# A change to a kernel

A Trainium2 kernel in Tile for eight cores. Each change is traced through the code before it is run; then its result is given, and at the end why.

## The inputs

From the reference program:

~~~python
kernel_name = 'mk_metaformer_d1_conv_nchw512_r2_ff7dfa'
~~~

The reference program's inputs, by name, type and shape, before any split over the cores:

~~~text
x: bfloat16 [4, 256, 32, 32]
L0_conv_gn_gamma: bfloat16 [256]
L0_conv_gn_beta: bfloat16 [256]
L0_conv_qkv_w: bfloat16 [768, 256, 16]
L0_conv_qkv_b: bfloat16 [768]
L0_conv_proj_w: bfloat16 [256, 256, 5]
L0_conv_proj_b: bfloat16 [256]
~~~

## The kernel

This version passes the check below. Parts that the changes do not touch are left out, as marked.

~~~python
from contextlib import ExitStack
from itertools import chain
import concourse.bass as bass
import concourse.tile as tile
from concourse import mybir
from concourse.libnrt import PhysicalAddress, logical_to_physical_core_id, get_dma_mask_from_physical
BF = mybir.dt.bfloat16
F32 = mybir.dt.float32
I32 = mybir.dt.int32
ALU = mybir.AluOpType
ACTF = mybir.ActivationFunctionType
AX = mybir.AxisListType
# ... lines 13 to 25 left out
def _phys(arm, rank):
    base = arm.logical - arm.logical % 8
    return logical_to_physical_core_id(base + rank, arm.node_id_4, trn_type="TRN2")
def _pick(mask, taken, n):
    got = [e for e in range(16) if (mask >> e) & 1 and not (taken >> e) & 1][:n]
    assert len(got) == n
    return sum(1 << e for e in got)
def kernel(tc, ins, outs):
# ... lines 34 to 42 left out
    V, S, P, T, Y = nc.vector, nc.scalar, nc.gpsimd, nc.tensor, nc.sync
    xf = x4[:, :, :, :].rearrange("b c h w -> b c (h w)")
    with (
        tc.sbuf_pool(name="const", bufs=1) as cp,
        tc.sbuf_pool(name="wts", bufs=1) as wp,
        tc.sbuf_pool(name="work", bufs=2) as kp,
        tc.sbuf_pool(name="shared", bufs=1) as sp,
        tc.psum_pool(name="ps", bufs=1) as pp,
    ):
        S.preload_act_table_set("natural_log_exp_and_others")
        x_sb = []
        for b in range(2):
            xt = cp.tile([128, 2, 1024], BF, name=f"x{b}")
            x_sb.append(xt)
        def load_x(b):
            for ct in range(2):
                Y.dma_start(out=x_sb[b][:, ct, :], in_=xf[b, ct * 128:(ct + 1) * 128, :])
        load_x(0)
        wn = wp.tile([128, 256, 16], BF, name="wn")
        for ch in range(2):
            Y.dma_start(out=wn[:, ch * 128:(ch + 1) * 128, :], in_=qkv_w[0:128, ch * 128:(ch + 1) * 128, :])
        gb = cp.tile([128, 2, 2], BF, name="gb")
        Y.dma_start(out=gb[:, 0, :], in_=gam[:].rearrange("(t p) -> p t", p=128))
        Y.dma_start(out=gb[:, 1, :], in_=bet[:].rearrange("(t p) -> p t", p=128))
        wvn = wp.tile([128, 128, 16], BF, name="wvn")
        for ct in range(2):
            Y.dma_start(out=wvn[ct * 64:(ct + 1) * 64, :, :], in_=qkv_w[128:192, ct * 128:(ct + 1) * 128, :])
        load_x(1)
        qb16 = cp.tile([128, 2], BF, name="qb16")
        P.memset(qb16[:], 0.0)
        Y.dma_start(out=qb16[:, 0:1], in_=qkv_b[0:128].rearrange("(p o) -> p o", o=1))
        Y.dma_start(out=qb16[0:64, 1:2], in_=qkv_b[128:192].rearrange("(p o) -> p o", o=1))
        pn = wp.tile([128, 2, 256, 5], BF, name="pn")
        for ot in range(2):
            Y.dma_start(out=pn[:, ot], in_=pw_d[ot * 128:(ot + 1) * 128, :, :])
        pb16 = cp.tile([128, 256], BF, name="pb16")
# ... lines 79 to 88 stand in the diff
        P.memset(gind[:], 1.0)
        P.affine_select(out=gind[:], in_=gind[:], compare_op=ALU.is_ge, fill=0.0, base=0,
                        pattern=[[-8, 16]], channel_multiplier=1)
        P.affine_select(out=gind[:], in_=gind[:], compare_op=ALU.is_ge, fill=0.0, base=7,
                        pattern=[[8, 16]], channel_multiplier=-1)
        eps_t = cp.tile([128, 2], F32, name="eps_t")
        P.memset(eps_t[:, 0:1], 1e-5)
        P.memset(eps_t[:, 1:2], 1e-6)
        ident = cp.tile([128, 128], BF, name="ident")
        P.memset(ident[:], 0.0)
        P.affine_select(out=ident[:], in_=ident[:], compare_op=ALU.not_equal, fill=1.0, base=0,
                        pattern=[[-1, 128]], channel_multiplier=1)
        eights = cp.tile([128, 32], BF, name="eights")
        P.memset(eights[:], 8.0)
        co_t = []
        for b in range(2):
            c = cp.tile([128, 8, 6], BF, name=f"co{b}")
            P.memset(c[:, :, 4], 0.0)
            co_t.append(c)
        exp_g = cp.tile([32, 256], F32, name="exp_g")
        P.memset(exp_g[:], 1.0)
        P.affine_select(out=exp_g[:], in_=exp_g[:], compare_op=ALU.is_ge, fill=0.0, base=0,
                        pattern=[[1, 256]], channel_multiplier=-8)
        P.affine_select(out=exp_g[:], in_=exp_g[:], compare_op=ALU.is_ge, fill=0.0, base=7,
                        pattern=[[-1, 256]], channel_multiplier=8)
        Z, QK, KZ, VT, HB = [], [], [], [], []
        for b in range(2):
            z = cp.tile([128, 4, 2, L], BF, name=f"z{b}")
            P.memset(z[:, :, :, 0:2], 0.0)
            P.memset(z[:, :, :, 257:260], 0.0)
            Z.append(z)
        gbf = cp.tile([128, 2, 2], F32, name="gbf")
        qbf = cp.tile([128, 2], F32, name="qbf")
# ... lines 122 to 128 stand in the diff
            qk = cp.tile([128, 1024], BF, name=f"qk{b}")
            kz = cp.tile([128, 1024], BF, name=f"kz{b}")
            QK.append(qk)
# ... lines 132 to 149 stand in the diff
        P.affine_select(out=iab[:, 1], in_=iab[:, 1], compare_op=ALU.not_equal, fill=1.0, base=-64,
                        pattern=[[-1, 64]], channel_multiplier=1)
        ci = cp.tile([128, 5, 16], I32, name="ci")
        P.iota(ci[:, 0], pattern=[[-255, 16]], base=4096, channel_multiplier=0)
        P.iota(ci[:, 1], pattern=[[-240, 16]], base=4096, channel_multiplier=0)
        P.iota(ci[:, 2], pattern=[[-255, 16]], base=4096, channel_multiplier=0)
# ... lines 156 to 162 stand in the diff
        P.memset(mask[:, 1:2], 240)
        P.memset(mask[:, 2:3], 15)
        P.tensor_copy(out=gbf[:], in_=gb[:])
        def clear():
# ... lines 167 to 174 stand in the diff
        def wq_tr(ct, b1):
            ps = pp.tile([128, 8, 128], BF, name="wtr", tag="cv", bufs=4)
            for b0 in range(2):
                for j in range(4):
                    k = 4 * j + 2 * b1 + b0
                    T.transpose(ps[:, b0 * 4 + j, :], wn[:, ct * 128:(ct + 1) * 128, k], ident[:])
            return ps
        def wq_ev(ct, b1, ps, eng):
            dst = wqk[:, ct, 6 * b1:6 * b1 + 3:2].rearrange("p i j o -> p i (j o)")
            sv = ps[:].rearrange("p (i j) o -> p i (j o)", i=2)
            if eng is S:
                S.copy(out=dst, in_=sv)
            else:
                V.tensor_copy(out=dst, in_=sv)
        def wq_comb(ct):
            w = wqk[:, ct].rearrange("p i j o -> p i (j o)")
            V.tensor_tensor(out=w[:, 1:8:6], in0=w[:, 0:7:6], in1=w[:, 2:9:6], op=ALU.add)
            V.tensor_tensor(out=w[:, 4], in0=w[:, 1], in1=w[:, 7], op=ALU.add)
        def wq_comb_p(ct, o, a, c, E=P):
            w = wqk[:, ct].rearrange("p i j o -> p i (j o)")
            E.tensor_tensor(out=w[:, o], in0=w[:, a], in1=w[:, c], op=ALU.add)
        def weights_v():
            for b1 in range(2):
                ps = pp.tile([128, 8, 128], BF, name="wvt", tag="s", bufs=2)
                for b0 in range(2):
                    for sl in range(4):
                        j = (sl // 2) + 2 * (sl % 2)
                        k = 4 * j + 2 * b1 + b0
                        T.transpose(ps[:, b0 * 4 + sl, :], wvn[:, :, k], ident[:])
                for b0 in range(2):
                    i = 6 * b1 + 2 * b0
                    dst = wv[:, :, i].rearrange("p t j (h o) -> p t (j h) o", h=2)
                    sv = ps[:, b0 * 4:b0 * 4 + 4].rearrange("p s (t o) -> p t s o", t=2)
                    S.copy(out=dst, in_=sv)
                yield
            for ct in range(2):
                w = wv[:, ct].rearrange("p i j o -> p i (j o)")
                V.tensor_tensor(out=w[:, 1:8:6], in0=w[:, 0:7:6], in1=w[:, 2:9:6], op=ALU.add)
                V.tensor_tensor(out=w[:, 3:6], in0=w[:, 0:3], in1=w[:, 6:9], op=ALU.add)
        def weights_p():
            for ct in range(2):
                for k0 in (0, 4):
                    ks = list(range(k0, min(k0 + 4, 5)))
                    ps = pp.tile([128, 8, 128], BF, name="wpt", tag="s", bufs=2)
                    for i, k in enumerate(ks):
                        for ot in range(2):
                            T.transpose(ps[:, i * 2 + ot, :], pn[:, ot, ct * 128:(ct + 1) * 128, k], ident[:])
                    n = len(ks)
                    S.copy(out=pT[:, ct, k0:k0 + n, :].rearrange("p k o -> p (k o)"),
                           in_=ps[:, 0:2 * n].rearrange("p a o -> p (a o)"))
                    yield
        def norm(b):
            xs = x_sb[b]
            xsq = kp.tile([128, 2, 1024], BF, name="xsq", tag="xsq", bufs=2)
            for ct in range(2):
                if b == 1 and ct == 1:
                    yield 0
                    S.activation(out=xsq[:, ct], in_=xs[:, ct], func=ACTF.Square)
                else:
                    E = V if b == 0 else P
                    E.tensor_tensor(out=xsq[:, ct], in0=xs[:, ct], in1=xs[:, ct], op=ALU.mult)
            yield 0
            pss = pp.tile([128, 2, 8], F32, name="pss", tag="av", bufs=1)
            for q, sr in ((0, xs), (1, xsq)):
                for j in range(8):
                    for ct in range(2):
                        T.matmul(pss[:, q, j:j + 1], lhsT=sr[:, ct, j * 128:(j + 1) * 128], rhs=ones[:],
                                 start=ct == 0, stop=ct == 1)
            yield 1
            pst = pp.tile([128, 8, 4, 16], F32, name="pst", tag="ptr", bufs=1)
            for q, sr in ((0, xs), (1, xsq)):
                for j in range(8):
                    for ct in range(2):
                        T.matmul(pst[:, j, 2 * q + ct, :], lhsT=sr[:, ct, j * 128:(j + 1) * 128], rhs=gind[:],
                                 start=True, stop=True)
            me = kp.tile([128, 8], F32, name="me", tag="me")
            V.tensor_scalar(out=me[:], in0=pss[:, 0], scalar1=1.0 / 256, scalar2=None, op0=ALU.mult)
            var = kp.tile([128, 8], F32, name="var", tag="var")
            V.scalar_tensor_tensor(out=var[:], in0=pss[:, 0], scalar=-1.0, in1=me[:], op0=ALU.mult, op1=ALU.mult)
            V.tensor_tensor(out=var[:], in0=pss[:, 1], in1=var[:], op=ALU.add)
            r = kp.tile([128, 8], F32, name="r", tag="r")
            S.activation(out=r[:], in_=var[:], func=ACTF.Ln, bias=eps_t[:, 1:2], scale=1.0 / 256)
            S.activation(out=r[:], in_=r[:], func=ACTF.Exp, scale=-0.5)
            gs = kp.tile([128, 8, 4, 16], BF, name="gs", tag="gs")
            S.copy(out=gs[:], in_=pst[:])
            yield 2
            co = co_t[b]
            V.tensor_copy(out=co[:, :, 0], in_=r[:])
            V.scalar_tensor_tensor(out=co[:, :, 2], in0=me[:], scalar=-1.0, in1=r[:], op0=ALU.mult, op1=ALU.mult)
            yield 3
# ... lines 265 to 267 left out
            def pg_mm():
                pg = pp.tile([32, 2], F32, name="pg", tag="av", bufs=1)
                PG.append(pg)
                n = 0
                for j in range(8):
                    for lhsT, c in ((gs[:, j, 0:2, :].rearrange("p t g -> p (t g)"), 0), (eights[:], 2),
                                    (gs[:, j, 2:4, :].rearrange("p t g -> p (t g)"), 4)):
                        T.matmul(pg[:], lhsT=lhsT, rhs=co[:, j, c:c + 2], start=n == 0, stop=n == 23)
                        n += 1
            def uhalf(hf, q):
                sl = slice(hf * 512, hf * 512 + 512)
                V.tensor_tensor(out=u[:, :, sl], in0=(u if q else xs)[:, :, sl],
                                in1=rb[:, q, sl].unsqueeze(1).to_broadcast([128, 2, 512]),
                                op=ALU.add if q else ALU.mult)
            for hf in range(2):
                for q in range(2):
                    prb = pp.tile([128, 512], F32, name="prb", tag="s", bufs=2)
                    for jj in range(4):
                        j = hf * 4 + jj
                        T.matmul(prb[:, jj * 128:(jj + 1) * 128], lhsT=co[:, j, 2 * q:2 * q + 1].to_broadcast([128, 128]),
                                 rhs=ident[:], start=True, stop=True)
                    S.copy(out=rb[:, q, hf * 512:(hf + 1) * 512], in_=prb[:])
                if hf == 0:
                    nmr = kp.tile([128, 8], F32, name="nmr", tag="nmr")
                    V.scalar_tensor_tensor(out=nmr[:], in0=me[:], scalar=-1.0, in1=r[:], op0=ALU.mult, op1=ALU.mult)
                    V.tensor_tensor(out=co[:, :, 5], in0=r[:], in1=r[:], op=ALU.mult)
                    V.tensor_tensor(out=co[:, :, 3], in0=nmr[:], in1=nmr[:], op=ALU.mult)
                    V.scalar_tensor_tensor(out=co[:, :, 1], in0=nmr[:], scalar=2.0, in1=r[:], op0=ALU.mult, op1=ALU.mult)
                    yield 4
                    pg_mm()
                    yield 5
            yield 6
            gm = kp.tile([32, 2], F32, name="gm", tag="gm")
            V.tensor_scalar(out=gm[:], in0=PG[0][:], scalar1=1.0 / 8192, scalar2=None, op0=ALU.mult)
            uhalf(0, 0)
            gv = kp.tile([32, 1], F32, name="gv", tag="gv")
            V.tensor_tensor(out=gv[:], in0=gm[:, 0:1], in1=gm[:, 0:1], op=ALU.mult)
            uhalf(0, 1)
            V.tensor_tensor(out=gv[:], in0=gm[:, 1:2], in1=gv[:], op=ALU.subtract)
            S.activation(out=gv[:], in_=gv[:], func=ACTF.Ln, bias=eps_t[0:32, 0:1])
            S.activation(out=gm[:, 1:2], in_=gv[:], func=ACTF.Exp, scale=-0.5)
            yield 7
            pe = pp.tile([128, 2, 2], F32, name="pe", tag="av", bufs=1)
            for ct in range(2):
                T.matmul(pe[:, ct, :], lhsT=exp_g[:, ct * 128:(ct + 1) * 128], rhs=gm[:], start=True, stop=True)
# ... lines 313 to 320 left out
            for ct in range(2):
                uv = u[:, ct].rearrange("p (n f) -> p f n", f=4)
                na = 2 if b == 0 else 3
                S.activation(out=z[:, 0:na, ct, 2:258], in_=uv[:, 1:1 + na], func=ACTF.Identity,
                             scale=ad[:, 0, ct:ct + 1], bias=ad[:, 1, ct:ct + 1])
# ... lines 326 to 332 left out
        def pre(b):
# ... lines 334 to 339 left out
            def sh(a):
# ... lines 341 to 358 left out
        def conv_qk(b):
            O = {}
            for i0 in (0, 1, 2):
# ... lines 362 to 367 left out
                for n1, (i1, dst) in enumerate(order):
                    i = 3 * i1 + i0
                    n = 0
                    for ct in range(2):
                        for j in range(4):
                            T.matmul(dst, lhsT=wqk[:, ct, i, j, :], rhs=G[b][i][:, ct, j:j + 256],
                                     start=n == 0, stop=n == 7)
                            n += 1
                    if i1 == 1:
                        if i0 == 1:
                            S.activation(out=s1[:], in_=m1[:], func=ACTF.Identity, bias=qbf[:, 0:1])
                        else:
                            S.copy(out=s1[:], in_=m1[:])
                    if n1 != 2:
                        yield
                o = kp.tile([128, 2, 256], F32, name=f"o{i0}", tag=f"o{i0}", bufs=1)
                V.tensor_tensor(out=o[:], in0=mA[:], in1=s1[:].unsqueeze(1).to_broadcast([128, 2, 256]), op=ALU.add)
                O[i0] = o
                if i0 != 0:
                    a0 = i0 - 1
                    for half, dstt, E in ((0, QK[b], V), (1, KZ[b], V)):
                        ps = slice(half * 64, half * 64 + 64)
                        dv = dstt[0:64, :].rearrange("p (n a c) -> p c a n", a=2, c=2)[:, a0]
                        E.tensor_tensor(out=dv, in0=O[2 * a0][ps], in1=O[1][ps], op=ALU.add)
                yield
        VAB = {}
        def conv_v(b):
# ... lines 395 to 397 left out
            for i0 in (1, 0, 2):
                mt = {}
                for i1 in (1, 0, 2):
                    i = 3 * i1 + i0
                    mt[i1] = pp.tile([128, NV], F32, name=f"mv{i1}", tag="cv", bufs=4)
                    n = 0
                    for ct in range(2):
                        for j in range(2):
                            T.matmul(mt[i1][:], lhsT=wv[:, ct, i, j, :], rhs=G[b][i][:, ct, j:j + NV],
                                     start=n == 0, stop=n == 3)
                            n += 1
                    if i1 == 1:
                        s1 = kp.tile([128, NV], F32, name="s1v", tag="s1", bufs=2)
                        o = kp.tile([128, 2, NV], F32, name=f"ov{i0}", tag=f"o{i0}", bufs=1)
                        O[i0] = o
                        if i0 == 1:
                            S.activation(out=s1[:], in_=mt[1][:], func=ACTF.Identity, bias=qbf[:, 1:2])
                        else:
                            S.copy(out=s1[:], in_=mt[1][:])
                    else:
                        V.tensor_tensor(out=o[:, i1 // 2], in0=mt[i1][:], in1=s1[:], op=ALU.add)
                    if i1 != 2:
                        yield
                if i0 != 1:
                    a0 = 0 if i0 == 0 else 1
                    dv = vab[:].rearrange("p (n a c) -> p c a n", a=2, c=2)[:, a0]
                    V.tensor_tensor(out=dv, in0=o[:], in1=O[1][:], op=ALU.add)
                yield
        SQ = {}
        def squares(b, a0):
# ... lines 428 to 430 left out
            for q, a in ((0, QK[b]), (1, KZ[b])):
                o = SQ[b][:, q].rearrange("p (n a c) -> p c a n", a=2, c=2)[:, a0]
                i = a[:].rearrange("p (n a c) -> p c a n", a=2, c=2)[:, a0]
                if a0 == 0:
                    P.tensor_tensor(out=o, in0=i, in1=i, op=ALU.mult)
                else:
                    S.activation(out=o, in_=i, func=ACTF.Square)
        mxn = cp.tile([128, 2, 2], BF, name="mxn")
        flag = cp.tile([1, 1], I32, name="flag")
        def bound1(b):
            pn2 = pp.tile([128, 2, 8], F32, name="pn2", tag="av", bufs=1)
            for q in range(2):
                for j in range(8):
                    T.matmul(pn2[:, q, j:j + 1], lhsT=SQ[b][:, q, j * 128:(j + 1) * 128], rhs=ones[:],
                             start=True, stop=True)
            V.tensor_reduce(out=mxn[:, b], in_=pn2[:], axis=AX.X, op=ALU.max)
        def bound2():
            pr = pp.tile([1, 4, 128], F32, name="pr", tag="av", bufs=1)
            for i in range(4):
                T.matmul(pr[:, i, :], lhsT=mxn[:, i // 2, i % 2:i % 2 + 1], rhs=ident[:], start=True, stop=True)
# ... lines 451 to 453 left out
            V.tensor_tensor(out=m2[:], in0=m4[:, :, 0], in1=m4[:, :, 1], op=ALU.mult)
            m1 = kp.tile([1, 1], F32, name="mm", tag="mm")
            V.tensor_tensor(out=m1[:], in0=m2[:, 0:1], in1=m2[:, 1:2], op=ALU.max)
            V.tensor_scalar(out=flag[:], in0=m1[:], scalar1=SAFE, scalar2=None, op0=ALU.is_gt)
        def true_max():
            f = nc.values_load(flag[0:1, 0:1], engines=[PEE, DVEE], min_val=0, max_val=1,
                               skip_runtime_bounds_check_because="a comparison writes 0 or 1")
            with tc.If(f > 0):
                for b in range(2):
                    mh = kp.tile([128, 8, 2], F32, name="mh", tag="mh", bufs=1)
                    for t in range(8):
                        for h in range(2):
                            ps = pp.tile([128, 512], F32, name="fs", tag="s", bufs=2)
                            T.matmul(ps[:], lhsT=QK[b][:, t * 128:(t + 1) * 128], rhs=KZ[b][:, h * 512:(h + 1) * 512],
                                     start=True, stop=True)
                            V.tensor_reduce(out=mh[:, t, h:h + 1], in_=ps[:], axis=AX.X, op=ALU.max)
                    mb = kp.tile([128, 8], BF, name="mb", tag="mb", bufs=1)
                    V.tensor_reduce(out=mb[:], in_=mh[:], axis=AX.X, op=ALU.max)
                    for h in range(2):
                        pm = pp.tile([128, 512], F32, name="pm", tag="s", bufs=2)
                        for t in range(4):
                            V.tensor_copy(out=lsel[:, 64:65], in_=mb[:, h * 4 + t:h * 4 + t + 1])
                            T.matmul(pm[:, t * 128:(t + 1) * 128], lhsT=lsel[:], rhs=ident[:], start=True, stop=True)
                        V.tensor_scalar(out=QK[b][64:65, h * 512:(h + 1) * 512], in0=pm[64:65, :], scalar1=-1.0,
                                        scalar2=None, op0=ALU.mult)
        def vtrans(b):
            pv = pp.tile([128, 8, 64], F32, name="pv", tag="ptr", bufs=1)
            for s in range(8):
                T.matmul(pv[:, s, :], lhsT=VAB[b][:, s * 128:s * 128 + 128], rhs=iab[:, 0], start=True, stop=False)
                T.matmul(pv[:, s, :], lhsT=VAB[b][:, s * 128 + 8:s * 128 + 136], rhs=iab[:, 1], start=False, stop=True)
            V.tensor_copy(out=VT[b][:, :, 0:64], in_=pv[:])
        PT = {}
        def scores(b, hf):
            pt = kp.tile([128, 8, 512], BF, name="pt", tag="pt", bufs=3)
            PT[b, hf] = pt
            for s in range(8):
                ps = pp.tile([128, 512], F32, name="sc", tag="s", bufs=2)
                T.matmul(ps[:], lhsT=KZ[b][:, s * 128:(s + 1) * 128], rhs=QK[b][:, hf * 512:(hf + 1) * 512],
                         start=True, stop=True)
                S.activation(out=pt[:, s, :], in_=ps[:], func=ACTF.Exp, scale=0.125)
                yield
        def attend(b, hf):
            pt = PT[b, hf]
            pa = pp.tile([128, 4, 65], F32, name="pa", tag="av", bufs=1)
            for t in range(4):
                for s in range(8):
                    T.matmul(pa[:, t, :], lhsT=pt[:, s, t * 128:(t + 1) * 128], rhs=VT[b][:, s, :],
                             start=s == 0, stop=s == 7)
                if t < 3:
                    yield
            rec = kp.tile([128, 4], F32, name="rec", tag="rec")
            V.reciprocal(out=rec[:], in_=pa[:, :, 64])
            ht = kp.tile([128, 4, 64], BF, name="ht", tag="ht")
            V.tensor_tensor(out=ht[:], in0=pa[:, :, 0:64], in1=rec[:].unsqueeze(2).to_broadcast([128, 4, 64]),
                            op=ALU.mult)
            yield
# ... lines 510 to 525 stand in the diff
                V.bn_aggr(out=rr[:, tt, 0:2], in_=bs[:])
            S.activation(out=rr[:, :, 2], in_=rr[:, :, 1], func=ACTF.Ln, bias=eps_t[:, 1:2])
            S.activation(out=rr[:, :, 2], in_=rr[:, :, 2], func=ACTF.Exp, scale=-0.5)
            yield
            V.scalar_tensor_tensor(out=rr[:, :, 3], in0=rr[:, :, 0], scalar=-1.0, in1=rr[:, :, 2],
                                   op0=ALU.mult, op1=ALU.mult)
            V.tensor_scalar(out=rr[:, :, 2], in0=rr[:, :, 2], scalar1=1.0, scalar2=None, op0=ALU.add)
            for tt in range(2):
                V.tensor_scalar(out=res[:, tt], in0=px[:, tt], scalar1=rr[:, tt, 2:3], scalar2=rr[:, tt, 3:4],
                                op0=ALU.mult, op1=ALU.add)
                P.tensor_tensor(out=res[:, tt], in0=res[:, tt], in1=pbf[:], op=ALU.add)
            yield
            hl = kp.tile([128, 2, 2, 256], BF, name="hl", tag="hl")
            RES[b] = hl
            V.tensor_copy(out=hl[:, 0], in_=res[:])
# ... lines 541 to 681 stand in the diff
            def step(g, n=1):
                for _ in range(n):
                    next(g, None)
            def warm(n):
                w = pp.tile([128, 512], F32, name="warm", tag="cv", bufs=4)
                for i in range(n):
                    T.matmul(w[:], lhsT=ident[:], rhs=x_sb[0][:, 0, 0:512], start=True, stop=True)
            n0, n1 = norm(0), norm(1)
            p0, p1 = pre(0), pre(1)
            with tc.manual_schedule(engines={PEE, DVEE, ACTE, POOL}):
# ... lines 692 to 699 left out
                wq_ev(0, 1, w01, S)
# ... lines 701 to 705 left out
                run(n0)
                wq_ev(1, 0, w10, V)
                wq_ev(1, 1, w11, S)
# ... lines 709 to 711 left out
                warm(4)
# ... lines 713 to 720 left out
            with tc.manual_schedule(engines={PEE}), ExitStack() as stack:
                wvg = weights_v()
                c0, c1 = conv_qk(0), conv_qk(1)
                step(c0)
                step(n1, 3)
                run(p0)
                wq_comb_p(0, 5, 2, 8, V)
                wq_comb_p(1, 5, 2, 8, V)
                step(c0, 2)
# ... lines 730 to 737 stand in the diff
                run(c0)
                run(p1)
                wpg = weights_p()
                r0, r1 = resid(0), resid(1)
                squares(0, 0)
                squares(0, 1)
                step(c1)
                step(wvg)
                step(c1)
                step(wvg)
                step(c1)
                step(wvg)
                step(wpg)
                step(c1)
                step(wpg)
                step(c1)
                run(wpg)
                step(c1)
                squares(1, 0)
                step(c1, 2)
                run(c1)
                squares(1, 1)
                bound1(0)
                v0, v1 = conv_v(0), conv_v(1)
                step(v0, 5)
                bound1(1)
# ... lines 764 to 778 stand in the diff
                step(bg)
                step(a0, 2)
                step(bg)
                vtrans(1)
                step(bg)
                run(a0)
                step(bg)
                step(a1, 2)
                step(bg)
                step(a1, 2)
                step(bg)
                step(r0)
                step(bg)
                run(a1)
                send_h(0)
# ... lines 794 to 838 stand in the diff
~~~

## The check

Each version is built for the chip and then run in the instruction-level simulator with its race detector on. The run must end, and the outputs must be finite and agree with the reference within bounds. A version can fail by a data race, a semaphore race, a deadlock, NaN or inf, wrong values, a read of memory that it has not written, or a refusal by the build. The simulator fills memory that was never written with NaN and refuses most reads of bytes that still belong to an earlier tile. Tile gives a tile its slot at its first write; tiles of one tag take their slots in the order in which the code first writes them, while other ready work may be reordered; a deadlock over slots is found when the kernel is built.

## Change 1, to the kernel above

~~~diff
--- before.py
+++ after.py
@@ -79,10 +79,11 @@
         Y.dma_start(out=pb16[:], in_=pb_d[:].rearrange("(o c) -> o c", o=1).to_broadcast([128, 256]))
         pid = Y.partition_id()
         head = pid % 4
-        xq = cp.tile([128, 2, 2, 256], BF, name="xq")
+        xq = cp.tile([128, 2, 2, 2, 128], BF, name="xq")
         for b in range(2):
             for ct in range(2):
-                Y.dma_start(out=xq[:, ct, b, :], in_=xf[b, ct * 128:(ct + 1) * 128, bass.ds(head * 256, 256)])
+                xv = xf[b, ct * 128:(ct + 1) * 128, :].rearrange("c (h t) -> c h t", h=2)
+                Y.dma_start(out=xq[:, ct, b], in_=xv[:, :, bass.ds(head * 128, 128)])
         ones = cp.tile([128, 1], BF, name="ones")
         P.memset(ones[:], 1.0)
         gind = cp.tile([128, 16], BF, name="gind")
@@ -122,7 +123,7 @@
         iab = cp.tile([128, 2, 64], BF, name="iab")
         code = cp.tile([128, 3, 16], F32, name="code")
         mask = cp.tile([128, 3], I32, name="mask")
-        code2 = cp.tile([128, 2, 24], F32, name="code2")
+        code2 = cp.tile([128, 2, 24], I32, name="code2")
         pbf = cp.tile([128, 256], F32, name="pbf")
         lsel = cp.tile([128, 128], BF, name="lsel")
         for b in range(2):
@@ -132,18 +133,17 @@
             KZ.append(kz)
             vt = cp.tile([128, 8, 65], BF, name=f"vt{b}")
             VT.append(vt)
-            hb = cp.tile([64, 1028], BF, name=f"hb{b}")
-            HB.append(hb)
-        hx = [sp.tile([128, 2, 260], BF, name=f"hx{b}") for b in range(2)]
-        gath = sp.tile([128, 2, 2, 8, 256], BF, name="gath")
-        glate = sp.tile([24, 2, 8, 256], BF, name="glate")
+            HB.append([cp.tile([64, 516], BF, name=f"hb{b}{hf}") for hf in range(2)])
+        hx = [[sp.tile([128, 2, 132], BF, name=f"hx{b}{hf}") for hf in range(2)] for b in range(2)]
+        gath = sp.tile([128, 2, 2, 2, 8, 128], BF, name="gath")
+        glate = sp.tile([24, 2, 2, 8, 128], BF, name="glate")
         for b in range(2):
             P.memset(QK[b][64:128, :].bitcast(I32), 0)
             P.memset(KZ[b][64:128, :].bitcast(I32), 0)
             P.memset(KZ[b][64:65, :].bitcast(I32), 0x3F803F80)
             P.memset(VT[b][:, :, 64:65], 1.0)
-            P.memset(HB[b][:, 0:2], 0.0)
-            P.memset(HB[b][:, 1026:1028], 0.0)
+            P.memset(HB[b][0][:, 0:2], 0.0)
+            P.memset(HB[b][1][:, 514:516], 0.0)
         P.memset(iab[:], 0.0)
         P.affine_select(out=iab[:, 0], in_=iab[:, 0], compare_op=ALU.not_equal, fill=1.0, base=0,
                         pattern=[[-1, 64]], channel_multiplier=1)
@@ -156,7 +156,7 @@
         P.iota(ci[:, 3], pattern=[[1, 16]], base=0, channel_multiplier=0)
         P.iota(ci[:, 4], pattern=[[16, 16]], base=0, channel_multiplier=0)
         P.tensor_copy(out=code[:], in_=ci[:, 0:3])
-        P.memset(code2[:], -1.0)
+        P.memset(code2[:], -1)
         P.tensor_copy(out=code2[:, 0, 0:16], in_=ci[:, 3])
         P.tensor_copy(out=code2[:, 1, 8:24], in_=ci[:, 4])
         P.memset(mask[:, 0:1], 15)
@@ -167,8 +167,8 @@
             P.tensor_copy(out=qbf[:], in_=qb16[:])
             P.tensor_copy(out=pbf[:], in_=pb16[:])
             P.memset(lsel[:], 0.0)
-            P.memset(gath[:].rearrange("p b t r f -> p (b t r f)").bitcast(I32), 0)
-            P.memset(glate[:].rearrange("p b r f -> p (b r f)").bitcast(I32), 0)
+            P.memset(gath[:].rearrange("p b c t r f -> p (b c t r f)").bitcast(I32), 0)
+            P.memset(glate[:].rearrange("p b t r f -> p (b t r f)").bitcast(I32), 0)
         wqk = wp.tile([128, 2, 9, 4, 128], BF, name="wqk")
         wv = wp.tile([128, 2, 9, 2, 128], BF, name="wv")
         pT = wp.tile([128, 2, 5, 256], BF, name="pT")
@@ -510,16 +510,39 @@
             ph = pp.tile([64, 512], BF, name="ph", tag="ptr", bufs=1)
             for t in range(4):
                 T.transpose(ph[:, t * 128:(t + 1) * 128], ht[:, t, :], ident[:])
-            V.tensor_copy(out=HB[b][:, 2 + hf * 512:2 + hf * 512 + 512], in_=ph[:])
+            V.tensor_copy(out=HB[b][hf][:, 2:514], in_=ph[:])
+            if hf == 0:
+                V.tensor_copy(out=HB[b][1][:, 0:2], in_=ph[:, 510:512])
+            elif b == 0:
+                V.tensor_copy(out=HB[b][0][:, 514:516], in_=ph[:, 0:2])
+            yield
+        def extra(b):
+            pe2 = pp.tile([128, 8, 2], F32, name="pe2", tag="ptr", bufs=1)
+            for s in range(8):
+                T.matmul(pe2[:, s, :], lhsT=KZ[b][:, s * 128:(s + 1) * 128], rhs=QK[b][:, 512:514], start=True, stop=True)
+            pt2 = kp.tile([128, 8, 2], BF, name="pt2", tag="pt2", bufs=1)
+            S.activation(out=pt2[:], in_=pe2[:], func=ACTF.Exp, scale=0.125)
+            yield
+            pa2 = pp.tile([2, 65], F32, name="pa2", tag="ptr", bufs=1)
+            for s in range(8):
+                T.matmul(pa2[:], lhsT=pt2[:, s, :], rhs=VT[b][:, s, :], start=s == 0, stop=s == 7)
+            rec2 = kp.tile([2, 1], F32, name="rec2", tag="rec2", bufs=1)
+            V.reciprocal(out=rec2[:], in_=pa2[:, 64:65])
+            ht2 = kp.tile([2, 64], BF, name="ht2", tag="ht2", bufs=1)
+            V.tensor_scalar(out=ht2[:], in0=pa2[:, 0:64], scalar1=rec2[:], scalar2=None, op0=ALU.mult)
+            yield
+            ph2 = pp.tile([64, 2], BF, name="ph2", tag="ptr", bufs=1)
+            T.transpose(ph2[:], ht2[:], ident[0:2, 0:2])
+            V.tensor_copy(out=HB[b][0][:, 514:516], in_=ph2[:])
             yield
         RES = {}
         def resid(b):
             res = kp.tile([128, 2, 256], F32, name="res", tag="res", bufs=1)
             rr = kp.tile([128, 2, 4], F32, name="rr", tag="rr")
-            px = pp.tile([128, 2, 256], BF, name="px", tag="ptr", bufs=1)
+            px = pp.tile([128, 2, 256], BF, name="px", tag="cv", bufs=4)
             for tt in range(2):
                 for ct in range(2):
-                    T.transpose(px[:, tt, ct * 128:(ct + 1) * 128], xq[:, ct, b, tt * 128:(tt + 1) * 128], ident[:])
+                    T.transpose(px[:, tt, ct * 128:(ct + 1) * 128], xq[:, ct, b, tt, :], ident[:])
             for tt in range(2):
                 bs = kp.tile([128, 6], F32, name="bs", tag="bs")
                 V.bn_stats(out=bs[:], in_=px[:, tt])
@@ -541,141 +564,157 @@
             V.tensor_tensor(out=hl[:, 1], in0=res[:], in1=hl[:, 0], op=ALU.subtract)
             yield
         PO = {}
-        def proj(b):
-            po = pp.tile([128, 2, 256], F32, name="po", tag="cv", bufs=4)
-            PO[b] = po
-            for tt in range(2):
+        GRP = [(0, (0, 1)), (1, (0,)), (1, (1,))]
+        def proj(g):
+            b, hfs = GRP[g]
+            po = pp.tile([128, len(hfs), 256], F32, name="po", tag="cv", bufs=4)
+            PO[g] = po
+            for tt, hf in enumerate(hfs):
                 for i in range(2):
-                    T.matmul(po[:, tt, :], lhsT=ident[:], rhs=RES[b][:, i, tt, :], start=tt == 0 and i == 0, stop=False,
+                    T.matmul(po[:, tt, :], lhsT=ident[:], rhs=RES[b][:, i, hf, :], start=tt == 0 and i == 0, stop=False,
                              skip_group_check=True)
             yield
-            for tt in range(2):
+            for tt, hf in enumerate(hfs):
                 n = 0
                 for ct in range(2):
                     for k in range(5):
-                        T.matmul(po[:, tt, :], lhsT=hx[b][:, ct, tt * 128 + k:tt * 128 + k + 128], rhs=pT[:, ct, k, :],
+                        T.matmul(po[:, tt, :], lhsT=hx[b][hf][:, ct, k:k + 128], rhs=pT[:, ct, k, :],
                                  start=False, stop=n == 9, skip_group_check=True)
                         n += 1
                     yield
         OG = {}
-        def ffn(b):
-            t = PO[b]
-            bs = kp.tile([128, 2, 6], F32, name="bs2", tag="bs2")
-            mv = kp.tile([128, 2, 2], F32, name="mv2", tag="mv2")
-            rr = kp.tile([128, 2], F32, name="rr2", tag="rr2")
-            for tt in range(2):
+        def ffn(g):
+            b, hfs = GRP[g]
+            N = len(hfs)
+            t = PO[g]
+            def tl(shape, dt, name):
+                return kp.tile(shape, dt, name=name, tag=f"{name}_{N}", bufs=N if N == 1 else 1) if N == 2 else                     kp.tile(shape, dt, name=name, tag=f"{name}_{N}", bufs=2)
+            bs = tl([128, N, 6], F32, "bs2")
+            mv = tl([128, N, 2], F32, "mv2")
+            rr = tl([128, N], F32, "rr2")
+            for tt in range(N):
                 V.bn_stats(out=bs[:, tt], in_=t[:, tt])
-            for tt in range(2):
+            for tt in range(N):
                 V.bn_aggr(out=mv[:, tt], in_=bs[:, tt])
             S.activation(out=rr[:], in_=mv[:, :, 1], func=ACTF.Ln, bias=eps_t[:, 0:1])
             S.activation(out=rr[:], in_=rr[:], func=ACTF.Exp, scale=-0.5)
             yield
-            nr = kp.tile([128, 2, 2], F32, name="nr", tag="nr")
+            nr = tl([128, N, 2], F32, "nr")
+            nn = tl([128, N, 64], F32, "nn")
+            for tt in range(N):
+                V.tensor_scalar(out=nn[:, tt], in0=t[:, tt, 0:64], scalar1=mv[:, tt, 0:1], scalar2=rr[:, tt:tt + 1],
+                                op0=ALU.subtract, op1=ALU.mult)
             V.scalar_tensor_tensor(out=nr[:, :, 1], in0=mv[:, :, 0], scalar=-1.0, in1=rr[:], op0=ALU.mult, op1=ALU.mult)
             V.tensor_scalar(out=nr[:, :, 0], in0=rr[:], scalar1=1.0, scalar2=None, op0=ALU.add)
-            nn = kp.tile([128, 2, 88], F32, name="nn", tag="nn")
-            for tt in range(2):
-                V.tensor_scalar(out=nn[:, tt], in0=t[:, tt, 0:88], scalar1=mv[:, tt, 0:1], scalar2=rr[:, tt:tt + 1],
-                                op0=ALU.subtract, op1=ALU.mult)
-            hp = kp.tile([128, 2, 4], F32, name="hp", tag="hp")
-            fl = kp.tile([128, 2, 2], F32, name="fl", tag="fl")
-            P.tensor_scalar(out=hp[:, :, 0:1], in0=nn[:, :, 0:1], scalar1=0.5, scalar2=None, op0=ALU.is_gt)
+            hp = tl([128, N, 4], I32, "hp")
+            fl = tl([128, N, 2], I32, "fl")
+            P.tensor_scalar(out=hp[:, :, 0:1], in0=nn[:, :, 0:1], scalar1=0.5, scalar2=15.0, op0=ALU.is_gt, op1=ALU.mult)
             P.tensor_scalar(out=hp[:, :, 1:3], in0=nn[:, :, 39:41], scalar1=0.5, scalar2=None, op0=ALU.is_gt)
             P.tensor_tensor(out=fl[:, :, 0], in0=hp[:, :, 0], in1=hp[:, :, 1], op=ALU.mult)
             P.tensor_tensor(out=hp[:, :, 3], in0=hp[:, :, 0], in1=fl[:, :, 0], op=ALU.subtract)
             P.tensor_tensor(out=fl[:, :, 1], in0=hp[:, :, 3], in1=hp[:, :, 2], op=ALU.mult)
             P.tensor_tensor(out=hp[:, :, 3], in0=fl[:, :, 0], in1=fl[:, :, 1], op=ALU.add)
-            P.tensor_scalar(out=hp[:, :, 3], in0=hp[:, :, 3], scalar1=-1024.0, scalar2=1024.0, op0=ALU.mult, op1=ALU.add)
-            c2 = kp.tile([128, 2, 48], F32, name="c2", tag="c2")
-            P.tensor_tensor(out=c2[:], in0=hp[:, :, 3:4].to_broadcast([128, 2, 48]),
-                            in1=code2[:].rearrange("p q i -> p (q i)").unsqueeze(1).to_broadcast([128, 2, 48]), op=ALU.add)
-            hm = kp.tile([128, 2, 3, 16], F32, name="hm", tag="hm")
+            P.tensor_scalar(out=hp[:, :, 3], in0=hp[:, :, 3], scalar1=-64, scalar2=960, op0=ALU.mult, op1=ALU.add)
+            c2 = tl([128, N, 48], I32, "c2")
+            P.tensor_tensor(out=c2[:], in0=hp[:, :, 3:4].to_broadcast([128, N, 48]),
+                            in1=code2[:].rearrange("p q i -> p (q i)").unsqueeze(1).to_broadcast([128, N, 48]), op=ALU.add)
+            hm = tl([128, N, 3, 16], F32, "hm")
             for w in range(3):
-                V.scalar_tensor_tensor(out=hm[:, :, w], in0=nn[:, :, 32 + 8 * w:48 + 8 * w], scalar=0.5,
-                                       in1=code[:, w].unsqueeze(1).to_broadcast([128, 2, 16]),
+                V.scalar_tensor_tensor(out=hm[:, :, w], in0=nn[:, :, 32 + 8 * w:48 + 8 * w] if w < 2 else nn[:, :, 48:64],
+                                       scalar=0.5, in1=code[:, w].unsqueeze(1).to_broadcast([128, N, 16]),
                                        op0=ALU.is_gt, op1=ALU.mult)
-            ix = kp.tile([128, 2, 3], I32, name="ix", tag="ix")
+            ix = tl([128, N, 3], I32, "ix")
             V.tensor_reduce(out=ix[:], in_=hm[:], axis=AX.X, op=ALU.max)
-            V.tensor_tensor(out=ix[:], in0=ix[:], in1=mask[:].unsqueeze(1).to_broadcast([128, 2, 3]), op=ALU.bitwise_and)
-            sh = kp.tile([128, 2, 3], I32, name="sh", tag="sh")
+            rg = tl([128, N, 24], F32, "rg")
+            for tt in range(N):
+                V.tensor_scalar(out=rg[:, tt], in0=t[:, tt, 64:88], scalar1=nr[:, tt, 0:1], scalar2=nr[:, tt, 1:2],
+                                op0=ALU.mult, op1=ALU.add)
+            sh = tl([128, N, 3], I32, "sh")
             V.tensor_tensor(out=sh[:, :, 0], in0=ix[:, :, 0], in1=ix[:, :, 1], op=ALU.bitwise_or)
-            V.tensor_tensor(out=sh[:, :, 1:3], in0=fl[:], in1=ix[:, :, 2:3].to_broadcast([128, 2, 2]), op=ALU.mult)
-            rg = kp.tile([128, 2, 24], F32, name="rg", tag="rg")
-            V.tensor_tensor(out=rg[:], in0=t[:, :, 64:88], in1=nn[:, :, 64:88], op=ALU.add)
+            V.tensor_tensor(out=sh[:, :, 1:3], in0=fl[:], in1=ix[:, :, 2:3].to_broadcast([128, N, 2]), op=ALU.bitwise_and)
             V.tensor_tensor(out=sh[:, :, 0], in0=sh[:, :, 0], in1=sh[:, :, 1], op=ALU.logical_shift_left)
             V.scalar_tensor_tensor(out=sh[:, :, 0], in0=sh[:, :, 0], scalar=255, in1=sh[:, :, 2],
                                    op0=ALU.bitwise_and, op1=ALU.logical_shift_right)
-            ri = kp.tile([128, 2, 2], I32, name="ri", tag="ri")
-            V.tensor_tensor(out=ri[:], in0=sh[:, :, 0:1].to_broadcast([128, 2, 2]),
-                            in1=mask[:, 0:2].unsqueeze(1).to_broadcast([128, 2, 2]), op=ALU.bitwise_and)
-            eq = kp.tile([128, 2, 2, 24], F32, name="eq", tag="eq")
+            ri = tl([128, N, 2], I32, "ri")
+            V.tensor_tensor(out=ri[:], in0=sh[:, :, 0:1].to_broadcast([128, N, 2]),
+                            in1=mask[:, 0:2].unsqueeze(1).to_broadcast([128, N, 2]), op=ALU.bitwise_and)
+            eq = tl([128, N, 2, 24], F32, "eq")
             V.tensor_tensor(out=eq[:], in0=c2[:].rearrange("p t (q i) -> p t q i", q=2),
-                            in1=ri[:].unsqueeze(3).to_broadcast([128, 2, 2, 24]), op=ALU.is_equal)
+                            in1=ri[:].unsqueeze(3).to_broadcast([128, N, 2, 24]), op=ALU.is_equal)
             V.scalar_tensor_tensor(out=rg[:], in0=eq[:, :, 0], scalar=2.0, in1=rg[:], op0=ALU.mult, op1=ALU.add)
-            o24 = kp.tile([128, 2, 24], BF, name="o24", tag="o24")
+            o24 = tl([128, N, 24], BF, "o24")
             V.scalar_tensor_tensor(out=o24[:], in0=eq[:, :, 1], scalar=2.0, in1=rg[:], op0=ALU.mult, op1=ALU.add)
-            o16 = kp.tile([128, 2, 256], BF, name="o16", tag="o16")
-            for tt in range(2):
+            o16 = tl([128, N, 256], BF, "o16")
+            for tt in range(N):
                 S.activation(out=o16[:, tt], in_=t[:, tt], func=ACTF.Identity, scale=nr[:, tt, 0:1],
                              bias=nr[:, tt, 1:2])
-            og = kp.tile([128, 2, 256], BF, name="og", tag="og")
-            ol = kp.tile([24, 256], BF, name="ol", tag="ol")
-            OG[b] = og, ol
-            pf = pp.tile([128, 2, 256], BF, name="pf", tag="ptr", bufs=1)
+            og = tl([128, 2, N, 128], BF, "og")
+            ol = tl([24, N, 128], BF, "ol")
+            OG[g] = og, ol
+            pf = pp.tile([128, 2, N, 128], BF, name="pf", tag="ptr", bufs=1)
             for ct in range(2):
-                for tt in range(2):
-                    T.transpose(pf[:, ct, tt * 128:(tt + 1) * 128], o16[:, tt, ct * 128:(ct + 1) * 128], ident[:])
+                for tt in range(N):
+                    T.transpose(pf[:, ct, tt], o16[:, tt, ct * 128:(ct + 1) * 128], ident[:])
             S.copy(out=og[:], in_=pf[:])
             yield
-            pl = pp.tile([24, 256], BF, name="pl", tag="av", bufs=1)
-            for tt in range(2):
-                T.transpose(pl[:, tt * 128:(tt + 1) * 128], o24[:, tt], ident[:])
+            pl = pp.tile([24, N, 128], BF, name="pl", tag="av", bufs=1)
+            for tt in range(N):
+                T.transpose(pl[:, tt], o24[:, tt], ident[:])
             V.tensor_copy(out=ol[:], in_=pl[:])
             yield
         if True:
-            def send_h(b):
+            def send_h(g):
+                b, hfs = GRP[g]
                 for arm in tc.SwitchCoreId([POOL]):
                     r = arm.logical % 8
                     h = r % 4
                     ps = _phys(arm, r)
                     tr, taken = [], 0
-                    for d in range(4):
-                        pd = _phys(arm, r - h + d)
-                        m = _pick(get_dma_mask_from_physical(ps, pd), taken, 4)
-                        taken |= m
-                        pa = PhysicalAddress.from_phys(pd, node_id=arm.node_id_4)
-                        dst = hx[b][(h % 2) * 64:(h % 2) * 64 + 64, h // 2, :]
-                        tr.append(bass.RemoteDMATransfer(
-                            dma_engine_mask=m, src=HB[b][:, d * 256:d * 256 + 260],
-                            dst=bass.Dst(dst, rid=pa.rid, pnc=pa.pnc, write_sem=cc.sems[b].sem)))
+                    for hf in hfs:
+                        for d in range(4):
+                            pd = _phys(arm, r - h + d)
+                            m = _pick(get_dma_mask_from_physical(ps, pd), taken, 4 // len(hfs))
+                            taken |= m
+                            pa = PhysicalAddress.from_phys(pd, node_id=arm.node_id_4)
+                            dst = hx[b][hf][(h % 2) * 64:(h % 2) * 64 + 64, h // 2, :]
+                            tr.append(bass.RemoteDMATransfer(
+                                dma_engine_mask=m, src=HB[b][hf][:, d * 128:d * 128 + 132],
+                                dst=bass.Dst(dst, rid=pa.rid, pnc=pa.pnc, write_sem=cc.sems[g].sem)))
                     cc.remote_dma_fused(tr)
-                cc.wait_inc(cc.sems[b], 16, acquire=[hx[b][:]])
-            def send_o(b, late):
-                sem = cc.sems[2 + 2 * b + late]
-                src = OG[b][late][:]
+                cc.wait_inc(cc.sems[g], 16, acquire=[hx[b][hf][:] for hf in hfs])
+            def send_o(g, late):
+                b, hfs = GRP[g]
+                sem = cc.sems[3 + 2 * g + late]
+                og = OG[g][late]
                 for arm in tc.SwitchCoreId([POOL]):
                     r = arm.logical % 8
                     ps, pd = _phys(arm, r), _phys(arm, 0)
                     m = get_dma_mask_from_physical(ps, pd)
                     pa = PhysicalAddress.from_phys(pd, node_id=arm.node_id_4)
                     if late:
-                        parts = [(m, src, glate[:, b, r, :])]
+                        parts = [(og[:, tt], glate[:, b, hf, r, :]) for tt, hf in enumerate(hfs)]
                     else:
-                        m0 = _pick(m, 0, bin(m).count("1") // 2)
-                        parts = [(m0, src[:, 0], gath[:, b, 0, r, :]), (m & ~m0, src[:, 1], gath[:, b, 1, r, :])]
-                    cc.remote_dma_fused([bass.RemoteDMATransfer(
-                        dma_engine_mask=mm, src=sr,
-                        dst=bass.Dst(dst, rid=pa.rid, pnc=pa.pnc, write_sem=sem.sem)) for mm, sr, dst in parts])
+                        parts = [(og[:, ct, tt], gath[:, b, ct, hf, r, :]) for ct in range(2) for tt, hf in enumerate(hfs)]
+                    tr, taken = [], 0
+                    for sr, dst in parts:
+                        mm = _pick(m, taken, bin(m).count("1") // len(parts))
+                        taken |= mm
+                        tr.append(bass.RemoteDMATransfer(
+                            dma_engine_mask=mm, src=sr,
+                            dst=bass.Dst(dst, rid=pa.rid, pnc=pa.pnc, write_sem=sem.sem)))
+                    cc.remote_dma_fused(tr)
                     if r == 0:
                         tot = sum(bin(get_dma_mask_from_physical(_phys(arm, s), pd)).count("1") for s in range(8))
-                        cc.wait_inc(sem, tot, acquire=[glate[:, b] if late else gath[:, b]])
-            def store(b, c0, c1, eng):
-                ov = out.rearrange("(a b) c h w -> b c a (h w)", a=2)[b, c0:c1]
-                if (c0, c1) == (64, 88):
-                    sv = glate[:, b]
-                else:
-                    sv = gath[c0 % 128:(c1 - 1) % 128 + 1, b, c0 // 128]
-                eng.dma_start(out=ov, in_=sv.rearrange("p (a q) f -> p a (q f)", a=2))
+                        cc.wait_inc(sem, tot, acquire=[(glate[:, b, hf] if late else gath[:, b, :, hf]) for hf in hfs])
+            def store(g, c0, c1, eng):
+                b, hfs = GRP[g]
+                for hf in hfs:
+                    ov = out.rearrange("(a b) c h w -> b c a (h w)", a=2)[b, c0:c1, :, hf * 512:hf * 512 + 512]
+                    if (c0, c1) == (64, 88):
+                        sv = glate[:, b, hf]
+                    else:
+                        sv = gath[c0 % 128:(c1 - 1) % 128 + 1, b, c0 // 128, hf]
+                    eng.dma_start(out=ov, in_=sv.rearrange("p (a q) f -> p a (q f)", a=2))
             def run(g):
                 for _ in g:
                     pass
@@ -730,8 +769,8 @@
                 step(n1, 2)
                 step(c0, 2)
                 step(n1)
-                cc = stack.enter_context(tc.collective(replica_groups=[list(range(8))], sems=6,
-                                                       shared_outs=[hx[0][:], hx[1][:], gath[:], glate[:]]))
+                cc = stack.enter_context(tc.collective(replica_groups=[list(range(8))], sems=9,
+                                                       shared_outs=[t[:] for t in (*hx[0], *hx[1], gath, glate)]))
                 step(c0)
                 run(n1)
                 step(p1, 3)
@@ -764,15 +803,16 @@
                 step(v0)
                 bound2()
                 run(v0)
+                step(v1, 2)
                 vtrans(0)
-                step(v1)
                 true_max()
                 bg = chain(scores(0, 0), scores(0, 1), scores(1, 0), scores(1, 1))
                 a0, a1, a2, a3 = attend(0, 0), attend(0, 1), attend(1, 0), attend(1, 1)
-                f0, f1 = ffn(0), ffn(1)
-                q0, q1 = proj(0), proj(1)
+                ex = extra(1)
+                f0, f1, f2 = ffn(0), ffn(1), ffn(2)
+                q0, q1, q2 = proj(0), proj(1), proj(2)
                 step(bg, 2)
-                for i in range(8):
+                for i in range(7):
                     step(v1)
                     step(bg, 1 + i % 2)
                 step(a0, 2)
@@ -794,45 +834,58 @@
                 run(r0)
                 step(bg, 2)
                 step(r1)
+                step(ex)
                 run(r1)
                 step(q0)
+                step(bg)
+                step(ex)
                 for i in range(4):
                     step(bg)
                     step(a2)
+                run(ex)
                 step(bg)
                 step(q0, 1)
                 step(bg)
                 run(a2)
+                send_h(1)
                 step(q0, 1)
                 step(bg)
-                step(q0, 2)
-                step(bg)
-                step(q0, 2)
-                step(bg)
-                step(q0, 2)
+                step(q0, 1)
+                step(bg)
+                step(q0, 1)
+                run(q0)
                 run(bg)
-                run(q0)
+                step(q1)
                 step(a3, 4)
+                step(f0)
                 run(a3)
-                send_h(1)
-                step(f0)
-                step(q1)
-                warm(5)
+                send_h(2)
+                run(q1)
+                step(q2)
                 step(f0)
                 send_o(0, 0)
-                run(f0)
-                send_o(0, 1)
-                run(q1)
-                step(f1)
                 store(0, 128, 256, Y)
                 store(0, 0, 64, Y)
                 store(0, 88, 128, Y)
+                run(f0)
+                send_o(0, 1)
                 store(0, 64, 88, Y)
                 step(f1)
+                run(q2)
+                step(f1)
                 send_o(1, 0)
-                run(f1)
-                send_o(1, 1)
                 store(1, 128, 256, Y)
                 store(1, 0, 64, Y)
                 store(1, 88, 128, Y)
-                store(1, 64, 88, S)
+                run(f1)
+                send_o(1, 1)
+                store(1, 64, 88, Y)
+                step(f2)
+                step(f2)
+                send_o(2, 0)
+                store(2, 128, 256, Y)
+                store(2, 0, 64, Y)
+                store(2, 88, 128, S)
+                run(f2)
+                send_o(2, 1)
+                store(2, 64, 88, S)
~~~

### Trace

1. The hunks, in order.
   - `xq` becomes [128, 2, 2, 2, 128], and its DMA takes 128 tokens of each half at `head * 128`.
   - `code2` becomes I32. `HB[b]` and `hx[b]` split into two halves of 516 and 132 columns. `gath` and `glate` gain a half axis, with memsets to match.
   - `attend` writes `HB[b][hf]` and the halo columns. `extra(b)` is new, with PSUM tag "ptr" and tiles `pt2`, `rec2`, `ht2`.
   - `px` moves from tag "ptr" to "cv".
   - `proj`, `ffn`, `send_h`, `send_o` and `store` go by three groups `GRP`. `ffn` gets tags per N and integer flags.
   - The collective takes 9 semaphores instead of 6.
   - The schedule changes: `step(v1, 2)`, a loop of 7 instead of 8, `ex` steps, and a new tail.

2. `xq`. `xv` is "c h t" with h=2, so t has 512 entries. `bass.ds(head * 128, 128)` with head at most 3 ends at 512. The destination `xq[:, ct, b]` is [128, 2, 128], and `resid` reads `xq[:, ct, b, tt, :]`. The shapes agree, with token hf*512 + head*128 + i.

3. Halos. Does every column of `HB[b][hf]` have a writer before its send?
   - Half 0: columns 0:2 are memset and 2:514 come from `ph`. Columns 514:516 come from `attend(0, 1)` for b=0 and from `extra(1)` for b=1.
   - Half 1: columns 0:2 come from `ph[:, 510:512]`, 2:514 from `ph`, and 514:516 are memset.
   - `send_h(0)` follows `run(a1)`. `send_h(1)` follows `run(ex)` and `run(a2)`. `send_h(2)` follows `run(a3)`.
   - The largest source slice is d=3, columns 384:516, which fits. Every column has its writer.

4. Semaphores. Group 0 sends 8 transfers on 2 engines each, so a receiver gets 4 sources × 2 halves × 2 = 16. Groups 1 and 2 give 4 × 4 = 16. `wait_inc(..., 16)` matches. `sems[g]` uses 0..2 and `sems[3 + 2 * g + late]` uses 3..8, which is nine. In `send_o`, `bin(m).count("1") // len(parts)` covers the whole mask if the count divides by 4. The mask function is not printed, so nothing further is drawn from it.

5. `ffn` arithmetic. `hp` column 0 is 0 or 15, so `fl` is 0 or 15 and `hp[3]` is 0 or 15. -64*15+960 = 0 and -64*0+960 = 960, and 960-1 exceeds 255, so no false match arises. Does dropping the mask on `ix` change the shift? 4096-255i has low byte i, and 4096-240i has low byte 16i. Later `bitwise_and` with 255 discards the upper bits after the left shift. `fl & ix2` gives the low four bits or 0. The values agree with the old ones. `rg` as t*(1+r) - mean*r equals t plus the normalised value.

6. PSUM slots. "ptr" with one buffer now takes, after `vtrans(1)` and two `ph`, the tiles `pe2`, `pa2`, `ph2`, then `ph`, `ph`, `pf` three times. Each is read by ACT or V before the next is first written, and none of those reads needs a later PE instruction. `px` in "cv" holds one of four slots until `run(r0)`, and the five tiles px, px, po, po, po pass through four slots with the first long released. No cycle shows.

7. `extra`. `pe2` matmuls read `KZ[1]` and `QK[1][:, 512:514]`, complete by then. `pa2` reads `VT[1]`, written by `vtrans(1)` earlier. The transpose takes [2, 64] with `ident[0:2, 0:2]` to [64, 2], an even run of 2-byte elements, which the Trainium skill's page on PSUM allows to land at its own addresses.

8. `v1`. `conv_v` yields three times for each of three `i0`, nine in all. `step(v1, 2)` plus seven is nine, as 1+8 was. All of `VAB[1]` is emitted before `vtrans(1)`.

9. `bg`. Shortening the loop also removes `bg` steps. Are the scores still ahead of each `attend`? Each `next` on `scores` emits one `s`, eight per generator, so step 8 completes pt(0,0), step 16 pt(0,1), step 24 pt(1,0).
   - Old count: 2 + (1+2+1+2+1+2+1+2 = 12) = 14. Seven single steps up to `send_h(0)` give 21, `step(bg, 2)` gives 23, and the loop's first `step(bg)` gives 24, just before the first `step(a2)`.
   - New count: 2 + (1+2+1+2+1+2+1 = 10) = 12. `step(a0, 2)` needs 8: met. The steps around `a0` and `vtrans(1)` give 13, 14, 15, and after `run(a0)` 16. `step(a1, 2)` needs 16: met exactly. Then 17, 18, 19 up to `send_h(0)`.
   - `step(bg, 2)` gives 21. The added `step(bg)` after `step(q0)` gives 22. In `for i in range(4)`, i=0, `step(bg)` gives 23, and then `step(a2)` runs.

10. What does that `step(a2)` read? `attend(1, 0)` sets `pt = PT[1, 0]`, and for t=0 runs `for s in range(8)`: `lhsT=pt[:, s, t * 128:(t + 1) * 128]`, s=7 included, before its first `yield`. At count 23 the last line emitted by `scores(1, 0)` is `S.activation(out=pt[:, 6, :], ...)`. `pt[:, 7, :]` is written only at count 24, in the loop's second trip. The PE order is fixed by `manual_schedule(engines={PEE})`, and Tile traces dependencies in program order, so the read cannot wait on a write traced after it. That write becomes the one that waits on the read.

11. What lies in those bytes? `pt` has `bufs=3`. pt(0,0) and pt(0,1) take two slots and pt(1,0) is the third tile of the tag, so its slot has had no earlier tile of the tag and row s=7 holds memory without a write. The other trips: at i=1 the count is 24 and t=1 reads complete data. `a3` starts after `run(bg)`, so it is in order. Only t=0 of `a2` reads early.

12. Weighing. Halos, semaphores, flags and slots close. The read of `pt[:, 7, 0:128]` in `a2`'s first step precedes its write on every schedule. The forecast is a read of memory never written; the NaN it would carry into `pa` is the consequence, ranked behind it.

Verdict before the run: it reads memory that it has not written, or goes out of bounds (chance of passing: 4 in 100).

### Result

The version read memory that it had not written, or went out of bounds.

~~~text
concourse.bass_interp.WorkerFailure: Worker process crashed during simulation: 1 (exit code 1), 8 (exit code 1)
Worker 1 raised RuntimeError: Attempt to read data for sbuf tensor pt_1363 (id: 120) accessed memory that's uninitialized
(The other workers' errors are in this exception's `raised`, and on stderr.)
~~~

## Trying a fix

Steps 9 to 11 found it: `pt_1363` is `PT[1, 0]`, and the first `step(a2)` reads its row s=7 at `bg` count 23, while count 24 writes it. Workers 1 and 8 name that tile as uninitialized. One more `bg` step is owed before the loop.

~~~diff
--- before.py
+++ after.py
@@ -838,5 +838,5 @@
                 run(r1)
                 step(q0)
-                step(bg)
+                step(bg, 2)
                 step(ex)
                 for i in range(4):
~~~

The count is now 21 + 2 = 23 before the loop, whose first `step(bg)` makes it 24, so all eight rows of `PT[1, 0]` precede `a2`. The fourth `pt` tile starts at 25, after `run(a0)` has freed its slot, and `run(bg)` still ends at 32 before `a3`. Slot order in "ptr" and "cv" is unchanged. What remains is a later fault that this read hid, in the halo sends, the integer flags or the final stores. Chance of passing: 87 in 100.

The patched version passed the check.

The pass confirms that the early read was the only failure that the check met; it was not run on a chip. The patch cures it: row 7 is now written before `step(a2)`. It gives up only a little of the interleaving: one more score row precedes the second `step(ex)`. A separate `step(bg)` right before the loop would do as well. The sentence before the patch that begins "Workers 1 and 8 name that tile" is false: the printed message gives the tile's name for worker 1 only, and worker 8 is shown only as "8 (exit code 1)".

## Why change 1 failed

The rule is in the code: `attend` reads all eight rows of its `pt` tile before its first `yield`, and each step of `bg` emits one row. Tile traces dependencies in program order, so a read waits only for writes that the code emits before it. Before the change, the loop's own first `step(bg)` was the step that completed `PT[1, 0]`, so the order held with none to spare. A chip would take whatever those bytes hold as attention weights (not run).

The trace in hindsight. Steps 9 and 10 decided it and hold: a recount agrees at each figure. Step 11 also holds that only t=0 of `a2` reads early. Its inference that the slot had held no earlier tile of the tag fits the message but is not settled: `pt(1,0)` is first written at step 17 of `bg`, after `run(a0)`, when the slot of `pt(0,0)` may be free again. The verdict does not turn on it, since row 7 of this tile is unwritten either way. The doubts closed in the halo, semaphore, `ffn`, PSUM and `v1` steps are supported by the patched version, which keeps all those lines and passes the simulator; this settles nothing about a chip. Step 4 left the engine mask count open, since its function is not printed.

To carry over. When a change moves or shortens interleaved generator steps, whether or not an engine is manually ordered, recount the producer's emitted steps up to the consumer's first step, which may read every row of the tile.
